# A change to a kernel

A Trainium2 kernel in Tile for eight cores. Each change is traced through the code before it is run; then its result is given, and at the end why.

## The inputs

From the reference program:

~~~python
kernel_name = 'mk_adaln_ffn_d1_seqx_r8_eb8bde'
~~~

The reference program's inputs, by name, type and shape, before any split over the cores:

~~~text
x: bfloat16 [128, 32, 256]
cond_2048: bfloat16 [128, 256]
L0_cond_W_ih: bfloat16 [256, 768]
L0_cond_W_hh: bfloat16 [256, 768]
L0_cond_b_ih: bfloat16 [768]
L0_cond_b_hh: bfloat16 [768]
L0_ffn_w_gate_up: bfloat16 [2048, 256]
L0_ffn_w_proj: bfloat16 [256, 1024]
~~~

## The kernel

This version passes the check below.

~~~python
import concourse.bass as bass
import concourse.tile as tile
from concourse import mybir
F32 = mybir.dt.float32
BF = mybir.dt.bfloat16
ACTF = mybir.ActivationFunctionType
ALU = mybir.AluOpType
ET = mybir.EngineType
B, T, D, H = 16, 32, 256, 1024
CORES = ("core_a", "core_b", "hbm")
def input_shard_spec():
    return {
        "x": (CORES, None, None),
        "cond_2048": (CORES, None),
        "L0_ffn_w_gate_up": (CORES, None),
        "L0_ffn_w_proj": (None, CORES),
    }
def kernel(tc, ins, outs):
    nc = tc.nc
    x, cond = ins["x"], ins["cond_2048"]
    w_ih, w_hh = ins["L0_cond_W_ih"], ins["L0_cond_W_hh"]
    b_ih, b_hh = ins["L0_cond_b_ih"], ins["L0_cond_b_hh"]
    w_gu, w_pj = ins["L0_ffn_w_gate_up"], ins["L0_ffn_w_proj"]
    out = outs[0]
    group = [list(range(8))]
    with (
        tc.sbuf_pool(name="const", bufs=1) as cp,
        tc.sbuf_pool(name="work", bufs=3) as wp,
        tc.psum_pool(name="psum", bufs=2) as pp,
    ):
        ident = cp.tile([128, 128], BF, name="ident")
        xt = [cp.tile([128, 256], BF, name=f"xt{c}") for c in range(4)]
        xtail = {}
        wih = cp.tile([128, 2, 768], BF, name="wih")
        whh = cp.tile([128, 2, 768], BF, name="whh")
        ct = cp.tile([B, 256], BF, name="ct")
        bias = cp.tile([12, 128], BF, name="bias")
        wn = cp.tile([128, 12, 64], BF, name="wn")
        x2 = [cp.tile([128, 2, 128], BF, name=f"x2_{c}") for c in range(4)]
        x4 = [cp.tile([128, 2, 128], BF, name=f"x4_{c}") for c in range(4)]
        hT = cp.tile([128, 2, T * B], BF, name="hT")
        h0 = cp.tile([128, 2, B], BF, name="h0")
        H0 = cp.tile([128, 2, B], BF, name="H0")
        wsend = cp.tile([128, 768], BF, name="wsend")
        every = cp.tile([128, 8, 768], BF, name="every")
        tr = [cp.tile([128, 2, B, 2], F32, name=f"tr{i}") for i in range(2)]
        selz = cp.tile([12, 6], BF, name="selz")
        sel4 = cp.tile([12, 6], BF, name="sel4")
        selR = cp.tile([12, 2, B], BF, name="selR")
        selZ = cp.tile([12, 2, B], BF, name="selZ")
        selN = cp.tile([12, 2, B, 2], BF, name="selN")
        ones = cp.tile([128, 1], BF, name="ones")
        mhalf = cp.tile([128, 1], F32, name="mhalf")
        warm = cp.tile([128, 8], F32, name="warm")
        pieces = [(0, 8, 1), (8, 8, 1), (16, 8, 1), (24, 4, 2), (28, 2, 4), (30, 2, 4)]
        recv = [cp.tile([n * B, 8, 256], BF, name=f"recv{i}") for i, (_, n, _) in enumerate(pieces)]
        def xsrc(t0, n):
            return x[:, t0 : t0 + n, :].rearrange("b t d -> t b d")
        nc.sync.dma_start(out=xt[0][:], in_=xsrc(0, 8))
        nc.scalar.dma_start(out=ct[:], in_=cond[:, :])
        nc.sync.dma_start(out=wih[:], in_=w_ih[:, :].rearrange("(k p) n -> p k n", p=128))
        nc.scalar.dma_start(out=bias[0:6, :], in_=b_ih[:].rearrange("(m p) -> m p", p=128))
        nc.scalar.dma_start(out=bias[6:12, :], in_=b_hh[:].rearrange("(m p) -> m p", p=128))
        nc.sync.dma_start(out=whh[:], in_=w_hh[:, :].rearrange("(k p) n -> p k n", p=128))
        nc.scalar.dma_start(
            out=wn[:, 0:8, :].rearrange("p (a g) e -> p a (g e)", a=2),
            in_=w_gu[:, :].rearrange("(a p) d -> p a d", p=128),
        )
        nc.sync.dma_start(
            out=wn[:, 8:12, :].rearrange("p (a g) e -> p a (g e)", a=2),
            in_=w_pj[:, :].rearrange("(a p) h -> p a h", p=128),
        )
        for c in range(1, 4):
            nc.sync.dma_start(out=xt[c][:], in_=xsrc(8 * c, 8))
        for i, (t0, n, _) in enumerate(pieces):
            if n == 8:
                xtail[i] = xt[t0 // 8]
            else:
                xtail[i] = cp.tile([n * B, 256], BF, name=f"xtail{i}")
                nc.sync.dma_start(out=xtail[i][:], in_=xsrc(t0, n))
        nc.gpsimd.memset(ident[:], 0.0)
        nc.gpsimd.affine_select(
            out=ident[:], in_=ident[:], compare_op=ALU.not_equal, fill=1.0,
            base=0, pattern=[[-1, 128]], channel_multiplier=1,
        )
        nc.vector.memset(warm[:], 0.0)
        nc.scalar.activation(out=warm[:], in_=warm[:], func=ACTF.Silu)
        for i in range(2):
            nc.vector.memset(tr[i][:], 0.0)
        nc.vector.memset(ones[:], 1.0)
        nc.vector.memset(mhalf[:], -0.5)
        nc.gpsimd.memset(selz[:], 0.0)
        nc.gpsimd.affine_select(
            out=selz[:], in_=selz[:], compare_op=ALU.not_equal, fill=2.0,
            base=-6, pattern=[[-1, 6]], channel_multiplier=1,
        )
        nc.gpsimd.affine_select(
            out=sel4[:], in_=selz[:], compare_op=ALU.not_equal, fill=4.0,
            base=0, pattern=[[-1, 6]], channel_multiplier=1,
        )
        nc.gpsimd.tensor_copy(
            out=selN[:, :, :, 0], in_=selz[:, 4:6].unsqueeze(2).to_broadcast([12, 2, B])
        )
        nc.gpsimd.tensor_copy(
            out=selN[:, :, :, 1], in_=sel4[:, 4:6].unsqueeze(2).to_broadcast([12, 2, B])
        )
        nc.gpsimd.affine_select(
            out=selz[:], in_=selz[:], compare_op=ALU.not_equal, fill=2.0,
            base=0, pattern=[[-1, 6]], channel_multiplier=1,
        )
        nc.gpsimd.tensor_copy(
            out=selR[:], in_=selz[:, 0:2].unsqueeze(2).to_broadcast([12, 2, B])
        )
        nc.gpsimd.tensor_copy(
            out=selZ[:], in_=selz[:, 2:4].unsqueeze(2).to_broadcast([12, 2, B])
        )
        with (
            tc.collective(
                replica_groups=group,
                shared_outs=[every[:]] + [r[:] for r in recv],
                sems=1 + len(pieces),
            ) as cc,
            tc.manual_schedule(engines={ET.PE, ET.Activation, ET.DVE, ET.Pool}),
        ):
            mm = nc.tensor.matmul
            def x_transpose(c):
                p = pp.tile([128, 2, 128], BF, name="g")
                for k in range(2):
                    nc.tensor.transpose(p[:, k, :], xt[c][:, k * 128 : (k + 1) * 128], ident[:])
                return p
            def x_copy(c, p):
                nc.scalar.mul(out=x2[c][:], in_=p[:], mul=2.0)
                nc.vector.tensor_scalar_mul(x4[c][:], p[:], 4.0)
            Rt, Zt, Nt = {}, {}, {}
            def gi_items(c):
                items = []
                def openR():
                    Rt[c // 2] = pp.tile([128, 16, 2, B], F32, name="r")
                    mm(Rt[c // 2][:], lhsT=bias[:], rhs=selR[:].unsqueeze(1).to_broadcast([12, 16, 2, B]),
                       start=True, stop=False, skip_group_check=True)
                def openZ():
                    Zt[c // 2] = pp.tile([128, 16, 2, B], F32, name="z")
                    mm(Zt[c // 2][:], lhsT=bias[:], rhs=selZ[:].unsqueeze(1).to_broadcast([12, 16, 2, B]),
                       start=True, stop=False, skip_group_check=True)
                def openN():
                    Nt[c] = pp.tile([128, 8, 2, B, 2], F32, name="n")
                    mm(Nt[c][:].rearrange("p t m b s -> p t (m b s)"), lhsT=bias[:],
                       rhs=selN[:].rearrange("p m b s -> p (m b s)").unsqueeze(1).to_broadcast([12, 8, 64]),
                       start=True, stop=False, skip_group_check=True)
                ts = slice(8 * (c % 2), 8 * (c % 2) + 8)
                def one(g, m, k):
                    lhsT = wih[:, k, g * 256 + m * 128 : g * 256 + m * 128 + 128]
                    if g == 2:
                        mm(Nt[c][:, :, m, :, 1], lhsT=lhsT, rhs=x4[c][:, k, :].rearrange("p (t b) -> p t b", b=B),
                           start=False, stop=False, skip_group_check=True)
                    else:
                        dst = (Rt if g == 0 else Zt)[c // 2]
                        mm(dst[:, ts, m, :], lhsT=lhsT, rhs=x2[c][:, k, :].rearrange("p (t b) -> p t b", b=B),
                           start=False, stop=False, skip_group_check=True)
                if c % 2 == 0:
                    items.append((512, openR))
                for m in range(2):
                    for k in range(2):
                        items.append((128, lambda m=m, k=k: one(0, m, k)))
                items.append((512, openN))
                for m in range(2):
                    for k in range(2):
                        items.append((128, lambda m=m, k=k: one(2, m, k)))
                if c % 2 == 0:
                    items.append((512, openZ))
                for m in range(2):
                    for k in range(2):
                        items.append((128, lambda m=m, k=k: one(1, m, k)))
                return items
            def wblk(g, m, k):
                return whh[:, k, g * 256 + m * 128 : g * 256 + m * 128 + 128]
            def hr(t, v):
                for m in range(2):
                    for k in range(2):
                        mm(Rt[t // 16][:, t % 16, m, :], lhsT=wblk(0, m, k), rhs=v[:, k, :],
                           start=False, stop=False, skip_group_check=True)
            def hz(t, v):
                for m in range(2):
                    for k in range(2):
                        mm(Zt[t // 16][:, t % 16, m, :], lhsT=wblk(1, m, k), rhs=v[:, k, :],
                           start=False, stop=False, skip_group_check=True)
            def hn(t, v):
                for m in range(2):
                    for k in range(2):
                        mm(Nt[t // 8][:, t % 8, m, :, :], lhsT=wblk(2, m, k),
                           rhs=v[:, k, :].unsqueeze(2).to_broadcast([128, B, 2]),
                           start=False, stop=False, skip_group_check=True)
            pe_q, act_q, dve_q, pool_q = [], [], [], []
            hm, sq, po = {}, {}, {}
            def unit(i, j0):
                t0, n, nj = pieces[i]
                nt = n * B
                tok = slice(t0 * B, t0 * B + nt)
                if j0 == 0:
                    hm[i] = cp.tile([128, 8, nt], BF, name=f"hm{i}")
                    sq[i] = cp.tile([128, 8, nt], BF, name=f"sq{i}")
                g = pp.tile([128, 2, nj, nt], F32, name="g")
                first = True
                for s in range(2):
                    for a in range(nj):
                        j = j0 + a
                        for k in range(2):
                            o = k * 256 + (j % 2) * 128
                            mm(g[:, s, a, :], lhsT=every[:, 4 * s + j // 2, o : o + 128], rhs=hT[:, k, tok],
                               start=first, stop=False, skip_group_check=True)
                            first = False
                def b():
                    sl = wp.tile([128, nj, nt], BF, name="sl")
                    nc.scalar.activation(out=sl[:], in_=g[:, 0], func=ACTF.Silu)
                    def c():
                        hj = hm[i][:, j0 : j0 + nj, :]
                        nc.vector.tensor_mul(hj, sl[:], g[:, 1])
                        live[0] -= 1
                        def d():
                            nc.gpsimd.tensor_mul(sq[i][:, j0 : j0 + nj, :], hj, hj)
                            if j0 + nj == 8:
                                for j in range(0, 8, 2):
                                    pe_q.append((560, lambda j=j: proj(i, j), j == 0))
                        pool_q.append(d)
                    dve_q.append(c)
                act_q.append(b)
            def proj(i, j0):
                t0, n, _ = pieces[i]
                nt = n * B
                if j0 == 0:
                    po[i] = pp.tile([128, 257], F32, name="g")
                p = po[i]
                for j in (j0, j0 + 1):
                    mm(p[:nt, 0:256], lhsT=hm[i][:, j, :], rhs=every[:, j, 512:768],
                       start=j == 0, stop=False, skip_group_check=True)
                    mm(p[:nt, 256:257], lhsT=sq[i][:, j, :], rhs=ones[:], start=False, stop=False, skip_group_check=True)
                if j0 == 6:
                    def e():
                        ms = wp.tile([128, 1], F32, name="ms")
                        nc.vector.tensor_scalar(out=ms[:nt], in0=p[:nt, 256:257], scalar1=1.0 / H,
                                                scalar2=1.1920928955078125e-07, op0=ALU.mult, op1=ALU.add)
                        inv = wp.tile([128, 1], F32, name="inv")
                        def pw():
                            nc.gpsimd.tensor_tensor(out=inv[:nt], in0=ms[:nt], in1=mhalf[:nt], op=ALU.pow)
                            def f():
                                ot = wp.tile([128, 256], BF, name="ot")
                                nc.vector.scalar_tensor_tensor(out=ot[:nt], in0=p[:nt, 0:256], scalar=inv[:nt],
                                                               in1=xtail[i][:nt], op0=ALU.mult, op1=ALU.add)
                                live[0] -= 1
                                pool_q.append(lambda: send(i, ot))
                            dve_q.append(f)
                        pool_q.append(pw)
                    dve_q.append(e)
            def send(i, ot):
                t0, n, _ = pieces[i]
                nt = n * B
                inc = cc.remote_dma_broadcast_einops(recv[i][:], ot[:nt], remote_sem=cc.sems[1 + i], repeat="R p f -> S p R f")
                cc.wait_inc(cc.sems[1 + i], 16, acquire=[recv[i][:]])
                for r in range(8):
                    nc.sync.dma_start(
                        out=out[r * B : (r + 1) * B, t0 : t0 + n, :].rearrange("b t d -> t b d"),
                        in_=recv[i][:, r, :],
                    )
            live = [0]
            def run_pe(budget):
                while pe_q and budget > 0:
                    cost, f, need = pe_q[0]
                    if need and live[0] >= 2:
                        break
                    pe_q.pop(0)
                    live[0] += need
                    f()
                    budget -= max(cost, 1)
            def flush(q, n=99):
                for _ in range(min(n, len(q))):
                    q.pop(0)()
            def quant():
                asum = cp.tile([128, 12], F32, name="asum")
                sc = cp.tile([128, 12], BF, name="scl")
                hf = cp.tile([128, 12], F32, name="hf")
                m1 = cp.tile([128, 12, 64], BF, name="m1")
                m2 = cp.tile([128, 12, 64], BF, name="m2")
                wq = cp.tile([128, 12, 64], BF, name="wq")
                nc.vector.tensor_reduce(out=asum[:], in_=wn[:], axis=mybir.AxisListType.X, op=ALU.add,
                                        apply_absolute_value=True)
                nc.vector.tensor_scalar(out=sc[:], in0=asum[:], scalar1=1.0 / 64, scalar2=1e-8, op0=ALU.mult, op1=ALU.max)
                nc.vector.tensor_scalar_mul(hf[:], sc[:], 0.5)
                hb = hf[:].unsqueeze(2).to_broadcast([128, 12, 64])
                sb = sc[:].unsqueeze(2).to_broadcast([128, 12, 64])
                nc.vector.tensor_tensor(out=m1[:], in0=wn[:], in1=hb, op=ALU.is_gt)
                nc.vector.scalar_tensor_tensor(out=m2[:], in0=wn[:], scalar=-1.0, in1=hb, op0=ALU.mult, op1=ALU.is_gt)
                nc.gpsimd.tensor_tensor(out=m1[:], in0=m1[:], in1=m2[:], op=ALU.subtract)
                nc.gpsimd.tensor_tensor(out=wq[:], in0=m1[:], in1=sb, op=ALU.mult)
                return wq
            def quant_transpose(wq):
                p = pp.tile([128, 768], BF, name="g")
                w = wq[:].rearrange("p g e -> p (g e)")
                for k in range(2):
                    for a in range(2):
                        nc.tensor.transpose(p[:, k * 256 + a * 128 : k * 256 + a * 128 + 128],
                                            w[:, a * 256 + k * 128 : a * 256 + k * 128 + 128], ident[:])
                for a in range(2):
                    nc.tensor.transpose(p[:, 512 + a * 128 : 640 + a * 128], w[:, 512 + a * 128 : 640 + a * 128], ident[:])
                def cp1():
                    nc.scalar.copy(wsend[:, 0:384], p[:, 0:384])
                    nc.scalar.copy(wsend[:, 384:768], p[:, 384:768])
                act_q.append(cp1)
            def wgather():
                cc.remote_dma_broadcast_einops(every[:], wsend[:], remote_sem=cc.sems[0], repeat="R p f -> S p R f")
                cc.wait_inc(cc.sems[0], 16, acquire=[every[:]])
            p0 = x_transpose(0)
            x_copy(0, p0)
            pc = pp.tile([128, 2, B], BF, name="g")
            for k in range(2):
                nc.tensor.transpose(pc[:, k, :], ct[:, k * 128 : (k + 1) * 128], ident[:B, :B])
            nc.scalar.mul(out=H0[:], in_=pc[:], mul=2.0)
            nc.vector.tensor_copy(h0[:], pc[:])
            for _, f in gi_items(0):
                f()
            wq = quant()
            h_prev = h0[:]
            u = v = None
            for t in range(T):
                if t == 0:
                    hr(0, H0)
                    hn(0, H0)
                    hz(0, H0)
                else:
                    hr(t, u)
                    hn(t, u)
                    hz(t, Hs)
                nc.scalar.activation(out=tr[t % 2][:, :, :, 1], in_=Rt[t // 16][:, t % 16], func=ACTF.Tanh, scale=0.25)
                flush(dve_q, 1)
                flush(pool_q)
                s = wp.tile([128, 64], F32, name="s")
                nc.vector.tensor_tensor_scan(
                    out=s[:], data0=tr[t % 2][:].rearrange("p m b s -> p (m b s)"),
                    data1=Nt[t // 8][:, t % 8].rearrange("p m b s -> p (m b s)"),
                    initial=0.0, op0=ALU.mult, op1=ALU.add)
                tz = wp.tile([128, 2, B], F32, name="tz")
                nc.scalar.activation(out=tz[:], in_=Zt[t // 16][:, t % 16], func=ACTF.Tanh, scale=0.25)
                v = wp.tile([128, 2, B], BF, name="v")
                nc.vector.scalar_tensor_tensor(out=v[:], in0=tz[:], scalar=1.0, in1=h_prev, op0=ALU.add, op1=ALU.mult)
                n_ = wp.tile([128, 2, B], F32, name="n_")
                nc.scalar.activation(
                    out=n_[:], in_=s[:].rearrange("p (m b s) -> p m b s", m=2, s=2)[:, :, :, 1], func=ACTF.Tanh, scale=0.25)
                u = wp.tile([128, 2, B], BF, name="u")
                nc.vector.scalar_tensor_tensor(out=u[:], in0=tz[:], scalar=1.0, in1=n_[:], op0=ALU.subtract, op1=ALU.mult,
                                               reverse0=True)
                if t == 0:
                    for c in range(1, 4):
                        x_copy(c, x_transpose(c))
                if t == 2:
                    quant_transpose(wq)
                if t == 3:
                    pool_q.append(wgather)
                if t % 8 == 0 and t + 8 < T:
                    pe_q[0:0] = [(c_, f_, False) for c_, f_ in gi_items(t // 8 + 1)]
                for i, (t0, n, nj) in enumerate(pieces):
                    if t == max(t0 + n, 9):
                        for j0 in range(0, 8, nj):
                            pe_q.append((4 * nj * max(32, n * B), lambda i=i, j0=j0: unit(i, j0), True))
                run_pe(800)
                flush(act_q)
                if t + 1 < T:
                    hr(t + 1, v)
                    hn(t + 1, v)
                Hs = wp.tile([128, 2, B], BF, name="Hs")
                nc.vector.tensor_add(Hs[:], u[:], v[:])
                hdst = hT[:, :, t * B : (t + 1) * B]
                nc.gpsimd.tensor_scalar_mul(hdst, Hs[:], 0.5)
                h_prev = hdst
            i = len(pieces) - 1
            for j0 in range(0, 8, pieces[i][2]):
                pe_q.append((0, lambda i=i, j0=j0: unit(i, j0), True))
            while pe_q or act_q or dve_q or pool_q:
                flush(dve_q)
                flush(pool_q)
                run_pe(1)
                run_pe(1)
                flush(act_q)
~~~

## The check

Each version is built for the chip and then run in the instruction-level simulator with its race detector on. The run must end, and the outputs must be finite and agree with the reference within bounds. A version can fail by a data race, a semaphore race, a deadlock, NaN or inf, wrong values, a read of memory that it has not written, or a refusal by the build. The simulator fills memory that was never written with NaN and refuses most reads of bytes that still belong to an earlier tile. Tile gives a tile its slot at its first write; tiles of one tag take their slots in the order in which the code first writes them, while other ready work may be reordered; a deadlock over slots is found when the kernel is built. The race detector takes semaphore waits and drains, with what follows from them, as order. Queue order serves between TensorE's matmuls and transposes, except in the row-tile case below; on another engine it does not order a compute instruction's write after an earlier compute instruction's read, whatever the distance. It also counts as data races, when nothing orders them, two engines on one PSUM bank and 32-partition quadrant, reads included; two matmuls from different row tiles of one tiling mode into one bank and quadrant; and two Pool instructions in which different Q7 cores both read or both write the same 16 partitions, the cores being counted from each operand's start partition. A wait on an engine's compute instruction covers its earlier compute instructions. Most reads of SBUF or PSUM bytes last written under another tensor's name are refused, padding included.

## Change 1, to the kernel above

~~~diff
--- before.py
+++ after.py
@@ -7,6 +7,7 @@
 ALU = mybir.AluOpType
 ET = mybir.EngineType
 B, T, D, H = 16, 32, 256, 1024
+WT = 7
 CORES = ("core_a", "core_b", "hbm")
 def input_shard_spec():
     return {
@@ -52,17 +53,18 @@
         ones = cp.tile([128, 1], BF, name="ones")
         mhalf = cp.tile([128, 1], F32, name="mhalf")
         warm = cp.tile([128, 8], F32, name="warm")
-        pieces = [(0, 8, 1), (8, 8, 1), (16, 8, 1), (24, 4, 2), (28, 2, 4), (30, 2, 4)]
-        recv = [cp.tile([n * B, 8, 256], BF, name=f"recv{i}") for i, (_, n, _) in enumerate(pieces)]
+        pieces = [(4 * i, 4, 4) for i in range(7)] + [(28, 2, 8), (30, 1, 8), (31, 1, 4)]
+        groups = [(0, 8), (8, 8), (16, 8), (24, 6), (30, 2)]
+        recv = [cp.tile([128, n, 256], BF, name=f"recv{i}") for i, (_, n) in enumerate(groups)]
         def xsrc(t0, n):
             return x[:, t0 : t0 + n, :].rearrange("b t d -> t b d")
         nc.sync.dma_start(out=xt[0][:], in_=xsrc(0, 8))
-        nc.scalar.dma_start(out=ct[:], in_=cond[:, :])
-        nc.sync.dma_start(out=wih[:], in_=w_ih[:, :].rearrange("(k p) n -> p k n", p=128))
         nc.scalar.dma_start(out=bias[0:6, :], in_=b_ih[:].rearrange("(m p) -> m p", p=128))
         nc.scalar.dma_start(out=bias[6:12, :], in_=b_hh[:].rearrange("(m p) -> m p", p=128))
+        nc.sync.dma_start(out=wih[:], in_=w_ih[:, :].rearrange("(k p) n -> p k n", p=128))
+        nc.scalar.dma_start(out=ct[:], in_=cond[:, :])
         nc.sync.dma_start(out=whh[:], in_=w_hh[:, :].rearrange("(k p) n -> p k n", p=128))
-        nc.scalar.dma_start(
+        nc.sync.dma_start(
             out=wn[:, 0:8, :].rearrange("p (a g) e -> p a (g e)", a=2),
             in_=w_gu[:, :].rearrange("(a p) d -> p a d", p=128),
         )
@@ -72,7 +74,7 @@
         )
         for c in range(1, 4):
             nc.sync.dma_start(out=xt[c][:], in_=xsrc(8 * c, 8))
-        for i, (t0, n, _) in enumerate(pieces):
+        for i, (t0, n) in enumerate(groups):
             if n == 8:
                 xtail[i] = xt[t0 // 8]
             else:
@@ -118,7 +120,7 @@
             tc.collective(
                 replica_groups=group,
                 shared_outs=[every[:]] + [r[:] for r in recv],
-                sems=1 + len(pieces),
+                sems=1 + len(groups),
             ) as cc,
             tc.manual_schedule(engines={ET.PE, ET.Activation, ET.DVE, ET.Pool}),
         ):
@@ -129,7 +131,10 @@
                     nc.tensor.transpose(p[:, k, :], xt[c][:, k * 128 : (k + 1) * 128], ident[:])
                 return p
             def x_copy(c, p):
-                nc.scalar.mul(out=x2[c][:], in_=p[:], mul=2.0)
+                if c:
+                    nc.scalar.mul(out=x2[c][:], in_=p[:], mul=2.0)
+                else:
+                    nc.vector.tensor_scalar_mul(x2[c][:], p[:], 2.0)
                 nc.vector.tensor_scalar_mul(x4[c][:], p[:], 4.0)
             Rt, Zt, Nt = {}, {}, {}
             def gi_items(c):
@@ -190,51 +195,61 @@
                         mm(Nt[t // 8][:, t % 8, m, :, :], lhsT=wblk(2, m, k),
                            rhs=v[:, k, :].unsqueeze(2).to_broadcast([128, B, 2]),
                            start=False, stop=False, skip_group_check=True)
-            pe_q, act_q, dve_q, pool_q = [], [], [], []
-            hm, sq, po = {}, {}, {}
+            pe_q, gi_q, act_q, dve_q, pool_q = [], [], [], [], []
+            hm = [cp.tile([128, 8, n * B], BF, name=f"hm{i}") for i, (_, n) in enumerate(groups)]
+            sq = [cp.tile([128, 8, n * B], BF, name=f"sq{i}") for i, (_, n) in enumerate(groups)]
+            todo = [8 * n for _, n in groups]
+            live = [0]
             def unit(i, j0):
                 t0, n, nj = pieces[i]
                 nt = n * B
-                tok = slice(t0 * B, t0 * B + nt)
-                if j0 == 0:
-                    hm[i] = cp.tile([128, 8, nt], BF, name=f"hm{i}")
-                    sq[i] = cp.tile([128, 8, nt], BF, name=f"sq{i}")
+                last = t0 == T - 1
+                gr = [q for q, (g0, gn) in enumerate(groups) if g0 <= t0 < g0 + gn][0]
+                off = (t0 - groups[gr][0]) * B
                 g = pp.tile([128, 2, nj, nt], F32, name="g")
                 first = True
-                for s in range(2):
-                    for a in range(nj):
-                        j = j0 + a
+                for a in range(nj):
+                    j = j0 + a
+                    for s in range(2):
                         for k in range(2):
                             o = k * 256 + (j % 2) * 128
-                            mm(g[:, s, a, :], lhsT=every[:, 4 * s + j // 2, o : o + 128], rhs=hT[:, k, tok],
+                            rhs = Hlast[0][:, k, :] if last else hT[:, k, t0 * B : t0 * B + nt]
+                            mm(g[:, s, a, :], lhsT=every[:, 4 * s + j // 2, o : o + 128], rhs=rhs,
                                start=first, stop=False, skip_group_check=True)
                             first = False
                 def b():
                     sl = wp.tile([128, nj, nt], BF, name="sl")
-                    nc.scalar.activation(out=sl[:], in_=g[:, 0], func=ACTF.Silu)
+                    nc.scalar.activation(out=sl[:], in_=g[:, 0], func=ACTF.Silu, scale=0.5 if last else 1.0)
                     def c():
-                        hj = hm[i][:, j0 : j0 + nj, :]
-                        nc.vector.tensor_mul(hj, sl[:], g[:, 1])
+                        hj = hm[gr][:, j0 : j0 + nj, off : off + nt]
+                        if last:
+                            nc.vector.scalar_tensor_tensor(out=hj, in0=g[:, 1], scalar=0.5, in1=sl[:], op0=ALU.mult, op1=ALU.mult)
+                        else:
+                            nc.vector.tensor_mul(hj, sl[:], g[:, 1])
                         live[0] -= 1
                         def d():
-                            nc.gpsimd.tensor_mul(sq[i][:, j0 : j0 + nj, :], hj, hj)
-                            if j0 + nj == 8:
-                                for j in range(0, 8, 2):
-                                    pe_q.append((560, lambda j=j: proj(i, j), j == 0))
+                            nc.gpsimd.tensor_mul(sq[gr][:, j0 : j0 + nj, off : off + nt], hj, hj)
+                            todo[gr] -= nj * n
+                            if gr == len(groups) - 1:
+                                if last:
+                                    pe_q.extend([(280, lambda j=j: proj(gr, j, 1), j == 0) for j in range(j0, j0 + nj)])
+                            elif todo[gr] == 0:
+                                pe_q[0:0] = [(280, lambda j=j: proj(gr, j, 1), j == 0) for j in range(8)]
                         pool_q.append(d)
-                    dve_q.append(c)
+                    dve_q.append((70 + nj * nt, c))
                 act_q.append(b)
-            def proj(i, j0):
-                t0, n, _ = pieces[i]
+            po = {}
+            def proj(i, j0, nj):
+                t0, n = groups[i]
                 nt = n * B
                 if j0 == 0:
                     po[i] = pp.tile([128, 257], F32, name="g")
                 p = po[i]
-                for j in (j0, j0 + 1):
+                for j in range(j0, j0 + nj):
                     mm(p[:nt, 0:256], lhsT=hm[i][:, j, :], rhs=every[:, j, 512:768],
                        start=j == 0, stop=False, skip_group_check=True)
                     mm(p[:nt, 256:257], lhsT=sq[i][:, j, :], rhs=ones[:], start=False, stop=False, skip_group_check=True)
-                if j0 == 6:
+                if j0 + nj == 8:
                     def e():
                         ms = wp.tile([128, 1], F32, name="ms")
                         nc.vector.tensor_scalar(out=ms[:nt], in0=p[:nt, 256:257], scalar1=1.0 / H,
@@ -242,26 +257,26 @@
                         inv = wp.tile([128, 1], F32, name="inv")
                         def pw():
                             nc.gpsimd.tensor_tensor(out=inv[:nt], in0=ms[:nt], in1=mhalf[:nt], op=ALU.pow)
-                            def f():
-                                ot = wp.tile([128, 256], BF, name="ot")
-                                nc.vector.scalar_tensor_tensor(out=ot[:nt], in0=p[:nt, 0:256], scalar=inv[:nt],
-                                                               in1=xtail[i][:nt], op0=ALU.mult, op1=ALU.add)
-                                live[0] -= 1
-                                pool_q.append(lambda: send(i, ot))
-                            dve_q.append(f)
+                            ot = wp.tile([128, 256], BF, name="ot")
+                            def f(h):
+                                cs = slice(128 * h, 128 * h + 128)
+                                nc.vector.scalar_tensor_tensor(out=ot[:nt, cs], in0=p[:nt, cs], scalar=inv[:nt],
+                                                               in1=xtail[i][:nt, cs], op0=ALU.mult, op1=ALU.add)
+                                if h:
+                                    live[0] -= 1
+                                    pool_q.append(lambda: send(i, ot))
+                            dve_q.append((260, lambda: f(0)))
+                            dve_q.append((260, lambda: f(1)))
                         pool_q.append(pw)
-                    dve_q.append(e)
+                    dve_q.insert(0, (75, e))
             def send(i, ot):
-                t0, n, _ = pieces[i]
+                t0, n = groups[i]
                 nt = n * B
-                inc = cc.remote_dma_broadcast_einops(recv[i][:], ot[:nt], remote_sem=cc.sems[1 + i], repeat="R p f -> S p R f")
+                cc.remote_dma_broadcast_einops(recv[i][:], ot[:nt], remote_sem=cc.sems[1 + i], repeat="R (t b) f -> S (R b) t f", sizes={"t": n, "b": B})
                 cc.wait_inc(cc.sems[1 + i], 16, acquire=[recv[i][:]])
-                for r in range(8):
-                    nc.sync.dma_start(
-                        out=out[r * B : (r + 1) * B, t0 : t0 + n, :].rearrange("b t d -> t b d"),
-                        in_=recv[i][:, r, :],
-                    )
-            live = [0]
+                nc.sync.dma_start(
+                    out=out[:, t0 : t0 + n, :], in_=recv[i][:],
+                )
             def run_pe(budget):
                 while pe_q and budget > 0:
                     cost, f, need = pe_q[0]
@@ -270,29 +285,46 @@
                     pe_q.pop(0)
                     live[0] += need
                     f()
-                    budget -= max(cost, 1)
-            def flush(q, n=99):
-                for _ in range(min(n, len(q))):
+                    budget -= cost
+            def flush(q):
+                for _ in range(len(q)):
                     q.pop(0)()
-            def quant():
-                asum = cp.tile([128, 12], F32, name="asum")
-                sc = cp.tile([128, 12], BF, name="scl")
-                hf = cp.tile([128, 12], F32, name="hf")
-                m1 = cp.tile([128, 12, 64], BF, name="m1")
-                m2 = cp.tile([128, 12, 64], BF, name="m2")
-                wq = cp.tile([128, 12, 64], BF, name="wq")
-                nc.vector.tensor_reduce(out=asum[:], in_=wn[:], axis=mybir.AxisListType.X, op=ALU.add,
-                                        apply_absolute_value=True)
-                nc.vector.tensor_scalar(out=sc[:], in0=asum[:], scalar1=1.0 / 64, scalar2=1e-8, op0=ALU.mult, op1=ALU.max)
-                nc.vector.tensor_scalar_mul(hf[:], sc[:], 0.5)
-                hb = hf[:].unsqueeze(2).to_broadcast([128, 12, 64])
-                sb = sc[:].unsqueeze(2).to_broadcast([128, 12, 64])
-                nc.vector.tensor_tensor(out=m1[:], in0=wn[:], in1=hb, op=ALU.is_gt)
-                nc.vector.scalar_tensor_tensor(out=m2[:], in0=wn[:], scalar=-1.0, in1=hb, op0=ALU.mult, op1=ALU.is_gt)
-                nc.gpsimd.tensor_tensor(out=m1[:], in0=m1[:], in1=m2[:], op=ALU.subtract)
-                nc.gpsimd.tensor_tensor(out=wq[:], in0=m1[:], in1=sb, op=ALU.mult)
-                return wq
-            def quant_transpose(wq):
+            def flush_dve(budget):
+                while dve_q and budget > 0:
+                    cost, f = dve_q[0]
+                    if cost > budget:
+                        break
+                    dve_q.pop(0)
+                    f()
+                    budget -= cost
+            asum = cp.tile([128, 12], F32, name="asum")
+            sc = cp.tile([128, 12], BF, name="scl")
+            hf = cp.tile([128, 12], F32, name="hf")
+            m1 = cp.tile([128, 12, 64], BF, name="m1")
+            m2 = cp.tile([128, 12, 64], BF, name="m2")
+            wq = cp.tile([128, 12, 64], BF, name="wq")
+            def quant_items():
+                def red(q):
+                    nc.vector.tensor_reduce(out=asum[:, q], in_=wn[:, q], axis=mybir.AxisListType.X, op=ALU.add,
+                                            apply_absolute_value=True)
+                def scales():
+                    nc.vector.tensor_scalar(out=sc[:], in0=asum[:], scalar1=1.0 / 64, scalar2=1e-8, op0=ALU.mult, op1=ALU.max)
+                    nc.vector.tensor_scalar_mul(hf[:], sc[:], 0.5)
+                def cmp1(q):
+                    nc.vector.tensor_tensor(out=m1[:, q], in0=wn[:, q], in1=hf[:, q].unsqueeze(2).to_broadcast([128, 4, 64]), op=ALU.is_gt)
+                def cmp2(q):
+                    nc.vector.scalar_tensor_tensor(out=m2[:, q], in0=wn[:, q], scalar=-1.0,
+                                                   in1=hf[:, q].unsqueeze(2).to_broadcast([128, 4, 64]), op0=ALU.mult, op1=ALU.is_gt)
+                    def pl():
+                        nc.gpsimd.tensor_tensor(out=m1[:, q], in0=m1[:, q], in1=m2[:, q], op=ALU.subtract)
+                        nc.gpsimd.tensor_tensor(out=wq[:, q], in0=m1[:, q], in1=sc[:, q].unsqueeze(2).to_broadcast([128, 4, 64]), op=ALU.mult)
+                    pool_q.append(pl)
+                qs = [slice(4 * i, 4 * i + 4) for i in range(3)]
+                its = [(330, lambda q=q: red(q)) for q in qs] + [(160, scales)]
+                for q in qs:
+                    its += [(330, lambda q=q: cmp1(q)), (330, lambda q=q: cmp2(q))]
+                return its
+            def quant_transpose():
                 p = pp.tile([128, 768], BF, name="g")
                 w = wq[:].rearrange("p g e -> p (g e)")
                 for k in range(2):
@@ -313,11 +345,13 @@
             pc = pp.tile([128, 2, B], BF, name="g")
             for k in range(2):
                 nc.tensor.transpose(pc[:, k, :], ct[:, k * 128 : (k + 1) * 128], ident[:B, :B])
-            nc.scalar.mul(out=H0[:], in_=pc[:], mul=2.0)
+            nc.vector.tensor_scalar_mul(H0[:], pc[:], 2.0)
             nc.vector.tensor_copy(h0[:], pc[:])
-            for _, f in gi_items(0):
+            first = gi_items(0)
+            for cost, f in sorted(first, key=lambda cf: -cf[0]):
                 f()
-            wq = quant()
+            dve_q.extend(quant_items())
+            Hlast = [None]
             h_prev = h0[:]
             u = v = None
             for t in range(T):
@@ -330,8 +364,9 @@
                     hn(t, u)
                     hz(t, Hs)
                 nc.scalar.activation(out=tr[t % 2][:, :, :, 1], in_=Rt[t // 16][:, t % 16], func=ACTF.Tanh, scale=0.25)
-                flush(dve_q, 1)
-                flush(pool_q)
+                if t:
+                    flush_dve(470)
+                    flush(pool_q)
                 s = wp.tile([128, 64], F32, name="s")
                 nc.vector.tensor_tensor_scan(
                     out=s[:], data0=tr[t % 2][:].rearrange("p m b s -> p (m b s)"),
@@ -347,35 +382,41 @@
                 u = wp.tile([128, 2, B], BF, name="u")
                 nc.vector.scalar_tensor_tensor(out=u[:], in0=tz[:], scalar=1.0, in1=n_[:], op0=ALU.subtract, op1=ALU.mult,
                                                reverse0=True)
-                if t == 0:
-                    for c in range(1, 4):
-                        x_copy(c, x_transpose(c))
-                if t == 2:
-                    quant_transpose(wq)
-                if t == 3:
+                if 1 <= t <= 3:
+                    x_copy(t, x_transpose(t))
+                if t % 8 == 0 and t + 8 < T:
+                    gi_q.extend(gi_items(t // 8 + 1))
+                if t == WT:
+                    quant_transpose()
+                if t == WT + 1:
                     pool_q.append(wgather)
-                if t % 8 == 0 and t + 8 < T:
-                    pe_q[0:0] = [(c_, f_, False) for c_, f_ in gi_items(t // 8 + 1)]
                 for i, (t0, n, nj) in enumerate(pieces):
-                    if t == max(t0 + n, 9):
+                    if t == max(t0 + n, WT + 4):
                         for j0 in range(0, 8, nj):
                             pe_q.append((4 * nj * max(32, n * B), lambda i=i, j0=j0: unit(i, j0), True))
-                run_pe(800)
+                quota = -(-len(gi_q) // max(1, 7 - t % 8))
+                spent = 0
+                for _ in range(quota):
+                    cost, f = gi_q.pop(0)
+                    f()
+                    spent += cost
+                run_pe(1200 - spent)
                 flush(act_q)
                 if t + 1 < T:
                     hr(t + 1, v)
                     hn(t + 1, v)
                 Hs = wp.tile([128, 2, B], BF, name="Hs")
                 nc.vector.tensor_add(Hs[:], u[:], v[:])
-                hdst = hT[:, :, t * B : (t + 1) * B]
-                nc.gpsimd.tensor_scalar_mul(hdst, Hs[:], 0.5)
-                h_prev = hdst
+                if t + 1 < T:
+                    hdst = hT[:, :, t * B : (t + 1) * B]
+                    nc.gpsimd.tensor_scalar_mul(hdst, Hs[:], 0.5)
+                    h_prev = hdst
+            Hlast[0] = Hs
             i = len(pieces) - 1
             for j0 in range(0, 8, pieces[i][2]):
                 pe_q.append((0, lambda i=i, j0=j0: unit(i, j0), True))
             while pe_q or act_q or dve_q or pool_q:
-                flush(dve_q)
+                run_pe(600)
+                flush(act_q)
+                flush_dve(99999)
                 flush(pool_q)
-                run_pe(1)
-                run_pe(1)
-                flush(act_q)
~~~

### Trace

1. The hunks, in order.
   - `WT = 7` is a new constant.
   - `pieces` now has ten entries and `groups` five. `recv` becomes `[128, n, 256]` per group.
   - The DMA issue order of `ct`, `bias` and `wih` changes, and one `wn` load moves to the sync queue.
   - `xtail` and `sems` follow `groups`: five groups, six semaphores.
   - `x_copy` for c = 0 writes `x2[0]` on VectorE.
   - `hm` and `sq` are per group, with a `todo` count. `unit` indexes through `gr` and `off`, and for t0 = 31 reads `Hlast[0]`.
   - `proj` takes `nj`. The final multiply-add is split in two column halves.
   - `send` rearranges `(t b)` on the source into `(R b) t`, with a single output DMA.
   - `flush_dve` has a budget. Quantisation is cut into ten queued items. `quant_transpose` runs at t = 7 and `wgather` is queued at t = 8.
   - `H0` moves to VectorE and `gi_items(0)` is sorted. `x_copy` for c = 1..3 moves from t = 0 to t = 1, 2, 3. `gi_q` gets its own quota per step. The final step skips its `hT` write.

2. PSUM shapes under tag "g", two slots. `[128, 2, nj, nt]` F32 gives 2·4·64 = 512 values for the first seven pieces, 2·8·32 = 512 for (28,2,8), 2·8·16 = 256 for (30,1,8) and 2·4·16 = 128 for the last. Each is at most one 2 KiB bank. Tags r, z, n and g at two slots each make eight banks, which fits.

3. `first=True` is set only on the first matmul of a `unit` tile, and every other matmul uses `start=False`. The Trainium skill's PSUM page says a first matmul clears the bits of the whole bank in the quadrants it writes, and later ones overwrite where the bit is clear. The new loop order a, s, k changes nothing there, because the outputs occupy disjoint columns.

4. Sorting `gi_items(0)` by cost puts openR, openN and openZ (512 each) first, then the twelve matmuls of 128 in their old order. Each opener precedes its users, and each tile has a bank to itself. This closes.

5. `Hlast`: the last step skips the 0.5 copy, so `Hs` holds 2h. `unit` compensates with `scale=0.5` inside Silu and `scalar=0.5` on `g[:, 1]`. `Hlast[0] = Hs` runs before the last piece's units are queued, and no later `Hs` takes the slot. The values close.

6. Now the split of `x_copy` against `gi_q`. The old code ran `for c in range(1, 4): x_copy(c, x_transpose(c))` at t = 0, before any item of `gi_items(1)`. The new code runs `if 1 <= t <= 3: x_copy(t, x_transpose(t))`, so `x2[1]` and `x4[1]` are first written at t = 1. Question: does any item of `gi_items(1)` run at t = 0?
   - At t = 0, `t % 8 == 0 and t + 8 < T` holds, so `gi_q.extend(gi_items(1))` runs.
   - For c = 1 there is no openR and no openZ. The list is four R matmuls, openN, four N matmuls and four Z matmuls: 13 items.
   - `quota = -(-len(gi_q) // max(1, 7 - t % 8))` is ceil(13/7) = 2.
   - `for _ in range(quota)` pops two items with no test of t. They are `one(0, 0, 0)` and `one(0, 0, 1)`.
   - Each issues `mm(dst[:, ts, m, :], lhsT=lhsT, rhs=x2[c][:, k, :]...)` with c = 1, into `Rt[0][:, 8:16, 0, :]`.

   So `x2[1][:, 0, :]` and `x2[1][:, 1, :]` are read at t = 0.

7. Does anything else write `x2[1]` earlier? The only writers of `x2` are the lines in `x_copy`. Before the loop only `x_copy(0, p0)` is called, and it writes `x2[0]` and `x4[0]`. No memset touches `x2`. Could the schedule move the copy forward? PE and Activation are under `manual_schedule`, and in the written order the copy follows the read. It is therefore a write after a read, and no dependency makes the read wait for it. The two matmuls read a tile that has never been written, on every run.

8. The remaining trips of the quota, for completeness: 13 → 11 → 9 → 7 → 5 → 3 → 1 → 0 over t = 0..6. At t = 1 the copy comes before the pops, so those reads are covered. For c = 2, started at t = 8, and c = 3, started at t = 16, the copies of t = 2 and t = 3 are long done. Only the first two items are exposed.

9. Quantisation against its transposes. `flush_dve(470)` runs once per step from t = 1, and it breaks on `cost > budget`. By hand:
   - t = 1, 2, 3: one `red` (330) each; 140 left, and the next 330 does not fit.
   - t = 4: `scales` (160); 310 left, less than 330, so it stops.
   - t = 5: cmp1 of groups 0:4. t = 6: cmp2 of 0:4, followed by its Pool item in `flush(pool_q)`, which writes `wq[:, 0:4]`.
   - t = 7: cmp1 of 4:8. t = 8: cmp2 of 4:8, with its Pool item. t = 9 and t = 10: the same for 8:12.

   No other entry shares `dve_q` then, since units start at t = WT + 4 = 11.

10. `quant_transpose()` runs at `t == WT`, which is 7. It transposes `w[:, a * 256 + k * 128 : ...]`, covering columns 0..511 (groups 0..7), and `w[:, 512 + a * 128 : ...]`, columns 512..767 (groups 8..11). At that point only `wq[:, 0:4]`, columns 0..255, has been written. Columns 256..767 are written by `pl` at t = 8 and t = 10, later in the code. This is a second read of unwritten bytes, and `wgather` would then broadcast what came out of it. A WT of 10 would be the first step at which all of `wq` exists.

11. The slot gate: units and `proj` at j = 0 take one from `live`, and units give theirs back in `c`, the projection in `f(1)`. `proj` placed at the front with `need` waits while live is 2. Live units drain through `act_q` and `dve_q`, which are not blocked by PE. Costs of 260 and of 70 + 256 = 326 fit the 470 budget. The largest, (28,2,8), is also 70 + 256 = 326. No stall is seen.

12. `send`: `ot[:nt]` has partitions (t b), and the destination is `recv[i]` with partitions (R b) and a t axis. 8·16 = 128 matches the tile and `out[:, t0 : t0 + n, :]`. The internals of `remote_dma_broadcast_einops` are not printed, so nothing is concluded from them.

13. Weighing. Two reads come before their writes. The earlier is certain on every schedule: at t = 0 TensorE streams `x2[1]`, whose first write stands at t = 1. The second, `wq` groups 4..11 at t = 7, is also certain but met later. NaN would spread through `Rt[0]` if the read were let through, but the read itself is what is met first. Wrong values or a race come lower, since nothing runs concurrently unordered here: the write stands after the read. The forecast is a read of memory that was never written.

Verdict before the run: it reads memory that it has not written, or goes out of bounds (chance of passing: 2 in 100).

### Result

The version read memory that it had not written, or went out of bounds.

~~~text
concourse.bass_interp.WorkerFailure: Worker process crashed during simulation: 1 (exit code 1), 2 (exit code 1), 3 (exit code 1), 4 (exit code 1), 5 (exit code 1), 6 (exit code 1), 7 (exit code 1), 8 (exit code 1)
Worker 1 raised RuntimeError: Attempt to read data for sbuf tensor x2_1_114 (id: 17) accessed memory that's uninitialized
(The other workers' errors are in this exception's `raised`, and on stderr.)
~~~

## Trying a fix

Steps 6 and 7 found the reported fault: the message's `x2_1_114` is `x2[1]`, read at t = 0 by the popped R matmuls, ahead of the t = 1 copy. Steps 9 and 10 found the same slip in `wq` at `WT = 7`. The quota must start at t = 1 and `WT` must be 10.

~~~diff
--- before.py
+++ after.py
@@ -8,5 +8,5 @@
 ET = mybir.EngineType
 B, T, D, H = 16, 32, 256, 1024
-WT = 7
+WT = 10
 CORES = ("core_a", "core_b", "hbm")
 def input_shard_spec():
@@ -395,5 +395,5 @@
                         for j0 in range(0, 8, nj):
                             pe_q.append((4 * nj * max(32, n * B), lambda i=i, j0=j0: unit(i, j0), True))
-                quota = -(-len(gi_q) // max(1, 7 - t % 8))
+                quota = -(-len(gi_q) // max(1, 7 - t % 8)) if t else 0
                 spent = 0
                 for _ in range(quota):
~~~

At t = 1 the copy of chunk 1 precedes the first pops, and 13 items still end by t = 6. The last `wq` write comes at the start of t = 10, before the transposes. The gather is issued at t = 12 and units start at 14, so later units queue up but drain after the loop. The unproven part is the regrouped broadcast into `(R b) t`, which the first fault hid; passing is still the likelier outcome. Chance of passing: 73 in 100.

The patched version passed the check.

The run confirms both edits together; neither was tested alone, and nothing was run on a chip. The patch cures both faults. It moves the two matmuls popped at t = 0 to later steps, and the first units from t = 11 to t = 14. "The quota must start at t = 1 and `WT` must be 10" is too strong: `x_copy(t + 1, x_transpose(t + 1))` under `if t < 3:` also mends the first, and a `WT` of 11 also follows the last write of `wq`.

## Why change 1 failed

The rule is that a matmul may not read memory before its first write, and the simulator enforces it by refusing the read. In the first passing kernel the t = 0 loop `for c in range(1, 4): x_copy(c, x_transpose(c))` stood before the queueing line, and `quant()` wrote all of `wq` before the time loop.

By the code's order a chip would also be harmed: the matmuls would add whatever the SBUF held into `Rt[0]` for steps 8 to 15 (not run).

The trace in hindsight. The forecast was right, and for the right cause. Steps 6 and 7 decided it. One detail of step 9 is false: at t = 3 the item that does not fit in the 140 left is `scales` (160), not another 330; the steps counted there stay the same. The second fault, in steps 9 and 10, holds on a recount, but the failing run stopped before it, so no run showed it. The patched version lacks it, since its transposes stand at t = 10, after the last Pool item. Step 12 checked only the shapes and left open a rearrangement whose internals are not printed; the patched version does not change `send`, and it passes in the simulator.

To carry over. When producers and consumers are spread over loop trips, and either side drains from a queue by a quota or budget, run the trips by hand until the first consumers have run. Check that no consumer comes before its producer, within one trip as well as across trips.
